# A change to a kernel

A Trainium2 kernel in Tile. Each change is traced through the code before it is run; then its result is given, and at the end why.

## The inputs

The reference program's inputs, by name, type and shape:

~~~text
x: float32 [4, 512, 512]
ctx_1024: float32 [4, 512, 256]
mask_BxS2_bf1: bool [4, 512]
L0_attn_Wq_w: float32 [512, 512]
L0_attn_Wq_b: float32 [512]
L0_attn_Wk_w: float32 [32, 512]
L0_attn_Wk_b: float32 [32]
L0_attn_Wv_w: float32 [32, 512]
L0_attn_Wv_b: float32 [32]
L0_xattn_Wq: float32 [128, 256]
L0_xattn_bq: float32 [128]
L0_xattn_Wk: float32 [128, 256]
L0_xattn_bk: float32 [128]
L0_ffn_gate_up_packed: int32 [2816, 64]
L0_ffn_gate_up_scales: float16 [4, 2816]
L0_ffn_down_packed: int32 [512, 176]
L0_ffn_down_scales: float16 [11, 512]
L1_attn_Wqkv_w: float32 [1536, 512]
L1_attn_Wqkv_b: float32 [1536]
L1_attn_out_w: float32 [512, 512]
L1_attn_out_b: float32 [512]
L1_xattn_Wq: float32 [512, 2048]
L1_xattn_Wk: float32 [256, 1024]
L1_xattn_Wv: float32 [256, 1024]
L1_xattn_Wo: float32 [2048, 512]
L1_ffn_Wr: float32 [32, 512]
L1_ffn_U: float32 [32, 512, 16]
L1_ffn_V: float32 [32, 16, 512]
L1_ffn_attr: float32 [32, 32]
L1_ffn_Wa: float32 [1, 32]
~~~

## The kernel

This version passes the check below. Parts that the changes do not touch are left out, as marked.

~~~python
import heapq
import math
from contextlib import ExitStack, nullcontext
import concourse.bass as bass
import concourse.tile as tile
from concourse import mybir
from concourse.masks import make_identity
from concourse._compat import with_exitstack
F32 = mybir.dt.float32
F32R = mybir.dt.float32r
F16 = mybir.dt.float16
BF16 = mybir.dt.bfloat16
# ... lines 13 to 18 left out
P = 128
NB = 4
S = 512
D = 512
QT = S // P
KC = D // P
NH = 16
HD = 32
# ... lines 27 to 29 left out
FI = 1408
NI = FI // P
XH = 128
# ... lines 33 to 38 left out
WBUFS = 11
START = 45.0
# ... lines 41 to 46 left out
BANKS = {"mm": 8}
Y = "mm", "mm", "mm", "mm"
TAGS = {"pj": "mm", "st": "mm", "sc": "mm", "acc": "mm"}
# ... lines 50 to 67 stand in the diff
DEBUG = None
W0, W1, WV, WO = 5.0, 0, 0, 0
ACT_EARLY = False
LEAD_FF = 8.0
M0 = 96
class View:
    def __init__(self, tile, ops=()):
        self.tile, self.ops = tile, ops
    def _op(name):
        return lambda self, *a, **k: View(self.tile, self.ops + ((name, a, k),))
# ... lines 78 to 80 left out
        got = self.tile.real()
# ... lines 82 to 85 left out
        got = self.tile.dtype
        for name, a, _ in self.ops:
            got = a[0] if name == "bitcast" else got
        return got
    def box(self):
        got = [(0, n) for n in self.tile.shape]
        for name, a, _ in self.ops:
            if name == "bitcast":
                continue
            if name == "__getitem__":
                for d, i in enumerate(a[0] if isinstance(a[0], tuple) else a):
                    if isinstance(i, slice):
                        lo, hi, _ = i.indices(self.tile.shape[d])
                    else:
                        lo, hi = i, i + 1
# ... lines 101 to 105 left out
        self.shape, self.dtype, self.make, self.key, self.cap = shape, dtype, make, key, cap
        self.got, self.seen, self.slot = None, [], None
# ... lines 108 to 111 left out
class Pool_:
    def __init__(self, pool, bufs, n):
        self.pool, self.bufs, self.n = pool, bufs, n
    def tile(self, shape, dtype, **k):
        tag = k.get("tag") or k["name"]
        def make(slot):
            where = {} if slot is None else {"tag": f"{tag}.{slot}", "bufs": 1}
            return self.pool.tile(list(shape), dtype, name=k["name"], **where)
        return View(Tile_(shape, dtype, make, (self.n, tag), k.get("bufs", self.bufs)))
class Task:
    def __init__(self, n, engine):
        self.n, self.engine, self.calls, self.preds, self.tiles = n, engine, [], {}, {}
        self.time = self.delay = self.columns = 0.0
class Recorder:
    def __init__(self):
# ... lines 127 to 138 stand in the diff
        if beside and last and last.engine == "tensor" and outs[0].tile in last.tiles:
            t = last
        else:
            t = Task(len(self.tasks), engine)
            self.tasks.append(t)
        t.calls.append((name, a, k))
        if engine == "tensor":
            n, (lo, hi) = width(outs[0]), ins[0].box()[0]
            if name == "transpose":
                n = n * (2 if ins[0].dtype() == F32 else 1)
            else:
                n = n * (4 if ins[0].dtype() == F32 else 1)
# ... lines 151 to 161 stand in the diff
                        t.preds[u] = True
                    inside = all(q <= p and s <= r for (p, s), (q, r) in zip(b, box))
                    if not (w and inside):
# ... lines 165 to 170 stand in the diff
    def __getattr__(self, name):
        return lambda *a, **k: self.rec.add(self.engine, name, a, k)
def width(v):
    n = 1
    for lo, hi in v.box()[1:]:
        n *= hi - lo
    return n
def cost(engine, name, outs, ins, k, nth):
    n = width((outs or ins)[0])
    narrow = any(v.dtype() in (U8, U16, F16, BF16) for v in (outs or ins)[:1])
    if engine == "sync" or name == "dma_start":
        lo, hi = (outs or ins)[0].box()[0]
        return 0.65, n * (hi - lo) * (2 if narrow else 4) / 360e3
    if engine == "tensor":
        f = ins[-1].dtype() == F32
        if name == "transpose":
            return n * (2 if f else 1) / 2400 + 0.0027, 0
        if nth > 1 or f:
            n = n / 2400 * (4 if f else 1)
            return n + 0.025 * nth + (nth - 1) // 4 * n, 0
        return n / 2400 * (1 if n >= 256 else 4) + 0.0027, 0
    if ins:
        n = min(n, width(ins[0])) if name in ("reciprocal", "transpose") else max(n, width(ins[0]))
    extra = sum(width(v) == 1 for v in ins[1:]) + (k.get('accum_out') is not None) * 0
    if engine == "gpsimd":
        if name == "memset":
            return 0.04 + n * 0.00083, 0
        return 0.95 if n < 64 else 0.17 + n * 0.00206, 0
    if engine == "scalar":
        accum = k.get("accum_out") is not None
        return 0.05 + n * 0.00083 + 0.093 * max(extra, accum) + 0.135 * accum, 0
    if name == "reciprocal":
        return 0.067 + n * 0.00625, 0
    if name in ("scalar_tensor_tensor", "tensor_scalar"):
        extra = 0.06 * extra
    else:
        extra = 0
    sb = all(v.tile.key[0] != "ps" for v in ins)
    if name in ("tensor_scalar", "tensor_copy") and sb or narrow:
        fast = narrow and name == "tensor_scalar"
        return 0.067 + extra + n * (0.00026 if fast else 0.00053), 0
    return 0.065 + extra + n * 0.00105, 0
LATENCY = {
    "tensor": {"vector": 0.2, "scalar": 0.2, "gpsimd": 0.23},
    "vector": {"vector": 0.13, "tensor": 0.22, "scalar": 0.17, "gpsimd": 0.16, "sync": 0.1},
    "scalar": {"scalar": 0.14, "tensor": 0.22, "vector": 0.13, "gpsimd": 0.17, "sync": 0.1},
    "gpsimd": {"gpsimd": 0.1, "tensor": 0.22, "vector": 0.07, "scalar": 0.08, "sync": 0.1},
# ... lines 218 to 223 stand in the diff
    for t in tasks:
        t.next = []
    for t in tasks:
        for p in t.preds:
            p.next.append(t)
    best = None
    for n in range(ROUNDS + 1):
        done = run(tasks, False)
# ... lines 232 to 238 stand in the diff
            break
# ... lines 240 to 247 stand in the diff
def run(tasks, back):
    for n, t in enumerate(tasks):
        t.n = n
        t.left = len(t.next if back else t.preds)
# ... lines 252 to 255 left out
    for t in tasks:
        for tile in t.tiles:
            if tile.cap:
                if not tile.users:
                    tile.end = 0.0
                    tag = tags.setdefault(
                        tile.key,
                        {"n": 0, "lo": 0, "got": set(), "free": [(0.0, i) for i in range(tile.cap)], "wait": []},
# ... lines 264 to 267 left out
    free = dict.fromkeys(("tensor", "vector", "scalar", "gpsimd", "sync"), 0.0 if back else 1.3)
    dma = {"free": 0.0, "ends": []}
    count = {}
    if not back:
        for n in range(WARM):
            k = int(free["tensor"] / TICK)
            count[k] = count.get(k, 0) + 4 * P
            free["tensor"] += 4 * P / 2400 * (1 if count.get(k - 1, 0) >= ENTRY else 2) + 0.0027
    future = {e: [] for e in free}
    ready = {e: [] for e in free}
    events, due = [], set()
    tiled = [False]
    def wake(t, e):
        ev = max(t, free[e]), e
        if ev not in due:
# ... lines 283 to 313 stand in the diff
                tile.live = True
                tile.slot = heapq.heappop(tag["free"])[1]
                tag["got"].add(tile.at)
                while tag["lo"] in tag["got"]:
                    tag["got"].remove(tag["lo"])
                    tag["lo"] += 1
                for e in tag["wait"]:
                    wake(now, e)
                tag["wait"] = []
        t.start = now
        t.end = now + t.time
        if t.engine == "tensor" and tiled[0] and not t.tiled:
# ... lines 326 to 328 left out
        if t.engine == "tensor" and not back:
            left, at = 1.0, now + t.end - t.start - t.time
            while left > 1e-9:
                k = int(at / TICK)
                time = t.time * (1 if count.get(k - 1, 0) >= ENTRY else 2)
# ... lines 334 to 338 left out
        free[t.engine] = t.end
# ... lines 340 to 345 left out
        for tile in t.tiles:
            if tile.cap:
                tile.users -= 1
                tile.end = max(tile.end, t.end)
                if not tile.users:
                    heapq.heappush(tile.tag["free"], (tile.end + SLOT, tile.slot))
                    for e in tile.tag["wait"]:
                        wake(tile.end + SLOT, e)
                    tile.tag["wait"] = []
# ... lines 355 to 359 left out
    for t in tasks:
        if not t.left:
            arm(t)
    done = []
    while events:
        now, e = heapq.heappop(events)
        due.remove((now, e))
        if now < free[e]:
            continue
        while future[e] and future[e][0][0] <= now:
            _, n, t = heapq.heappop(future[e])
            heapq.heappush(ready[e], (n, t))
# ... lines 372 to 385 stand in the diff
    assert len(done) == len(tasks), (len(done), len(tasks))
    return done
@with_exitstack
def decoder_kernel(ctx: ExitStack, tc: tile.TileContext, a: dict, out: bass.AP):
# ... lines 390 to 394 left out
    base = pool("base", None)
    small = pool("small", 4)
    wp = pool("weights", WBUFS)
    tp_ = pool("tiles", TBUFS)
    dram = pool("scratch", None, space=bass.MemoryType.DRAM)
    ps = pool("ps", 1, space=PSUM)
    x = base.tile([P, NB * QT, D], F32, name="x")
    for t in range(QT):
        nc.sync.dma_start(x[:, t, :], a["x"][0, t * P : (t + 1) * P, :])
    cols = base.tile([P, 19], F32, name="cols")
# ... lines 405 to 413 stand in the diff
    nc.vector.tensor_copy(identr, ident)
    ones = base.tile([P, HD], F32, name="ones")
    nc.gpsimd.memset(ones, 1.0)
    mhalf = base.tile([P, QT], F32, name="mhalf")
    nc.gpsimd.memset(mhalf, -0.5)
    shift = base.tile([P, 1], I32, name="shift")
    nc.gpsimd.iota(shift, pattern=[[0, 1]], base=0, channel_multiplier=1)
    nc.vector.tensor_scalar(shift, shift, 3, 2, ALU.bitwise_and, ALU.logical_shift_left)
    nc.vector.tensor_scalar(shift, shift, 12, None, ALU.bitwise_xor)
    desc_i = base.tile([P, NS], I32, name="desc_i")
    nc.gpsimd.iota(desc_i, pattern=[[-1, NS]], base=NS, channel_multiplier=0)
    desc = base.tile([P, NS], F32, name="desc")
# ... lines 426 to 434 left out
    def put(t0, t1, fns):
        for j, fn in enumerate(fns):
            clock["n"] += 1
            heapq.heappush(plan, (t0 + (t1 - t0) * (j + 0.5) / len(fns), clock["n"], fn))
    def after(dt, fn):
        put(clock["now"] + dt, clock["now"] + dt, [fn])
    def urgent(n):
        return tc.high_priority(n) if n else nullcontext()
    def f32(t):
        return t.bitcast(F32)
    def T(dt=F32, shape=(P, S), name="t"):
        return tp_.tile(list(shape), dt, tag="t", name=name)
    def pair(shape=(P, S), name="p"):
        return T(F32R, shape, name + "h"), T(F32R, shape, name + "l")
    def psum(tag):
        tag = TAGS.get(tag, tag)
        return ps.tile([P, S], F32, tag=tag, name=tag, bufs=BANKS[tag])
    def mm(dst, pairs, start=True, stop=True):
        for i, (l, r) in enumerate(pairs):
            nc.tensor.matmul(
                dst, lhsT=l, rhs=r, start=start and i == 0, stop=stop and i == len(pairs) - 1
            )
    def three(dst, pairs, start=True, stop=True):
        got = []
        for (lh, ll), (rh, rl) in pairs:
            got += [(lh, rh), (lh, rl), (ll, rh)]
# ... lines 461 to 472 stand in the diff
          with urgent(UL):
            if bias is None:
                nc.vector.tensor_tensor(lo, src, f32(hi), ALU.subtract)
            else:
                nc.vector.scalar_tensor_tensor(lo, src, bias, f32(hi), ALU.add, ALU.subtract)
        after(dt, high)
# ... lines 479 to 486 stand in the diff
        nc.vector.tensor_tensor(x[:, t, :], x[:, t, :], src, ALU.add)
    tok = lambda t: slice(t * P, (t + 1) * P)
    ALL = slice(None)
    stored, early = {}, []
    def split_weight(key, src, cols, keep=True, act=False):
        w = wp.tile([P, 2, S], F32R, tag="w", name="w")
        st = T(name="ws")
        nc.sync.dma_start(st if cols is None else st.rearrange("p (c o) -> p c o", c=cols), src)
        split_sbuf((w[:, 0, :], w[:, 1, :]), st, 3.5, act)
        if keep:
            stored[key] = dram.tile([P, 2, S], F32R, name=f"scr_{len(stored)}")
            after(8, lambda: nc.sync.dma_start(f32(stored[key]), f32(w)))
        return w
    def weight(t, key, src, cols=None, keep=False):
# ... lines 501 to 514 stand in the diff
        return w.rearrange("(c p) o -> p c o", p=P)
    def block_turn(tiles, got):
        tr, dr = [None] * 2, [None] * 2
        def turn(t):
            for j in range(2):
                if t == 0:
                    tr[j] = wp.tile([P, 2 * S], F32, tag="w", name="tr")
# ... lines 522 to 532 left out
        def back(k):
# ... lines 534 to 547 left out
    def layernorm_T(t0, t1, b, on_act=0, blocks=False):
        st = {"hT": [None] * KC, "h": [None] * QT}
        def stats(t):
            if t == 0:
                st["mv"] = small.tile([P, QT, 2], F32, name="mv")
            s6 = small.tile([P, 6], F32, name="s6")
            nc.vector.bn_stats(s6, x[:, b * QT + t, :])
            nc.vector.bn_aggr(st["mv"][:, t, :], s6)
        def rstd():
            var = small.tile([P, QT], F32, name="var")
            nc.vector.tensor_scalar(var, st["mv"][:, :, 1], LN_EPS, None, ALU.add)
            st["rstd"] = small.tile([P, QT], F32, name="rstd")
            inv_sqrt(st["rstd"], var)
            if on_act:
                st["nb"] = small.tile([P, QT], F32, name="nb")
                nc.vector.scalar_tensor_tensor(
                    st["nb"], st["mv"][:, :, 0], -1.0, st["rstd"], ALU.mult, ALU.mult
# ... lines 565 to 587 stand in the diff
                nc.tensor.transpose(tp[:, tok(t)], st["h"][t][:, c * P : (c + 1) * P], ident)
            st["hT"][c] = pair(name="hT")
            split(st["hT"][c], tp)
# ... lines 591 to 593 left out
        put(t0, m, [lambda t=t: stats(t) for t in range(QT)])
        put(m, m, [rstd])
# ... lines 596 to 614 left out
    def project(t0, t1, w, hT, n, done, tag="pj"):
        pieces(t0, t1, n, lambda k: (w(k), at(hT[k])), done, tag)
    def pieces(t0, t1, n, operands, done, tag="pj", wide=False):
        got = {}
# ... lines 619 to 629 left out
        got = [T(F32R, name="stack") for _ in range(HG)]
# ... lines 631 to 651 left out
    def group(t0, per, u, keys, values, done, on_dve, lead):
        def score(h, t):
            if h == 0 and t == 0:
                u["nm"] = small.tile([P, QT, HG], F32, name="nm")
            sc = psum("sc")
            nc.tensor.matmul(
                sc, lhsT=u["qs"][h][0:M0, tok(t)], rhs=keys(h)[0:M0, :], start=True, stop=True
# ... lines 659 to 663 left out
        def maxima():
# ... lines 665 to 668 left out
            def turn():
                tag = TAGS.get("pj", "pj")
                tp = ps.tile([P, S], F32R, tag=tag, name="pjm", bufs=BANKS[tag])
# ... lines 672 to 688 left out
        def exps(k, h):
            st = psum("st")
            nc.tensor.matmul(
                st,
                lhsT=keys(h)[0 : M0 + 2, tok(k)],
# ... lines 694 to 697 left out
            pT = u["pT"][k, h] = T(name="pT")
            def exp():
                with urgent(UE):
                    nc.scalar.activation(pT, st, AF.Exp, scale=1.0 / math.sqrt(HD))
            after(0.3, exp)
            def add():
# ... lines 704 to 711 stand in the diff
            if k == 0:
                u["po"] = psum("acc")
            for h in range(HG):
                nc.tensor.matmul(
                    u["po"][h * HD : (h + 1) * HD, :],
                    lhsT=values(h, k),
                    rhs=u["pT"][k, h],
                    start=(k == 0),
                    stop=(k == QT - 1),
# ... lines 721 to 727 stand in the diff
            for n, row in enumerate(rows):
                for h in range(HG):
                    nc.tensor.matmul(
                        pd[h * HD : (h + 1) * HD, :],
# ... lines 732 to 736 left out
            done(u["oT"], pd)
# ... lines 738 to 761 left out
    for b in range(NB):
# ... lines 763 to 777 left out
        def energies(t, u=u):
            sc = psum("sc")
            three(sc, [(at(u["qk"][0], ALL, tok(t)), at(u["qk"][1]))])
            nm = small.tile([P, 1], F32, name="nmx")
            e = u["at"][t] = T(name="at")
            den = small.tile([P, 1], F32, name="den")
            rec = small.tile([P, 1], F32, name="rec")
            after(
                0.5, lambda: nc.vector.tensor_reduce(nm, sc, AX.X, ALU.max, negate=True)
            )
            after(
# ... lines 789 to 795 stand in the diff
                nc.tensor.transpose(tp[:, tok(t)], u["at"][t][:, k * P : (k + 1) * P], ident)
            aT = wp.tile([P, 2, S], F32R, tag="w", name="aT")
            split((aT[:, 0, :], aT[:, 1, :]), tp)
            mixing[b, k] = dram.tile([P, 2, S], F32R, name=f"mix_{b}_{k}")
# ... lines 800 to 802 left out
    now = START
    per = PER_L0
    wq0 = [weight(-24 + c, ("q0", c), a["wq0"][c * P : (c + 1) * P, :]) for c in range(KC)]
    wkv = weight(-25, "kv0", chunks(a["wkv0"]), KC)
    for b in range(NB):
# ... lines 808 to 810 left out
        def turn_values(kv=kv):
            pv = psum("pj")[:, 0 : QT * HD].rearrange("p (k e) -> p k e", k=QT)
# ... lines 813 to 833 left out
        for c in range(KC):
# ... lines 835 to 840 left out
            project(
                t0 - A0 * per - W0,
                t0 - A0 * per + W0,
                lambda k, c=c: wq0[k](slice(c * P, (c + 1) * P)),
                hT,
                KC,
                queries,
            )
# ... lines 849 to 855 stand in the diff
                    pdn = psum("pj")[:, 0 : QT * HG].rearrange("p (t h) -> p t h", t=QT)
                    for t in range(QT):
                        nc.tensor.transpose(pdn[:, t, :], d4[0:HG, tok(t)], ident[0:HG, 0:HG])
                    after(0.5, lambda: nc.vector.reciprocal(rd, pdn))
                def weighted_back():
                    pon = psum("pj")
                    for t in range(QT):
                        nc.tensor.transpose(pon[:, tok(t)], oT[:, tok(t)], ident)
                    on = T(name="on")
                    def over():
                        nc.vector.tensor_tensor(
                            on.rearrange("p (g e) -> p g e", e=HD),
                            pon.rearrange("p (g e) -> p g e", e=HD),
                            rd.rearrange("p t h -> p (t h)")
                            .unsqueeze(2)
                            .to_broadcast([P, QT * HG, HD]),
                            ALU.mult,
# ... lines 873 to 880 stand in the diff
                after(4.5, sums_back)
                after(4.6, weighted_back)
            group(
                t0, per, u, lambda h, kv=kv: kv["ks"], lambda h, k, kv=kv: kv["v"][:, k, :], turn_back, ADD0, BL0
            )
    now += 16 * per
    def dequant(i):
        w = wp.tile([P, 4 * S], U16, tag="w", name="dw")
        nc.sync.dma_start(w, a["fp4"][i].rearrange("h k o -> h (k o)").unsqueeze(1).to_broadcast([HD, 4, 4 * S]))
        unpack(i, False, w[:, 0 : 2 * S], None)
        after(5, lambda: unpack(i, True, w[:, 2 * S : 3 * S], w[:, 3 * S : 4 * S].bitcast(F16)))
    def unpack(i, down, w, sc):
# ... lines 893 to 897 left out
        steps = [
# ... lines 899 to 902 left out
            lambda: dve.tensor_scalar(g, fb, 0.25, -0.25, ALU.min, ALU.add),
            lambda: dve.tensor_tensor(g, fb, g, ALU.add),
            lambda: dve.tensor_scalar(w, w, 0x8000, None, ALU.bitwise_and),
            lambda: dve.tensor_tensor(w, w, g.bitcast(U16), ALU.bitwise_or),
        ]
# ... lines 908 to 924 stand in the diff
    for b in range(NB):
        t0 = now + b * per
        aT = [None] * KC
        def load(k, aT=aT, b=b):
            w = wp.tile([P, 2, S], F32R, tag="w", name="aT")
            nc.sync.dma_start(f32(w), f32(mixing[b, k]))
            aT[k] = w[:, 0, :], w[:, 1, :]
        put(t0 - 0.9 * per, t0 - 0.3 * per, [lambda k=k, f=load: f(k) for k in range(KC)])
        hT = layernorm_T(t0 - 1.3 * per, t0 - 0.05 * per, b, NA["X0"])
        def mix(t, b=b, hT=hT, aT=aT):
            po = psum(("acc", "st")[t % 2])
            three(po, [(at(hT[c], ALL, tok(t)), at(aT[c])) for c in range(KC)])
# ... lines 937 to 949 stand in the diff
            sq = T(name="sq")
            nc.scalar.activation(sq, ys[t], AF.Square, accum_out=ss[:, t : t + 1])
        def root():
            ms = small.tile([P, QT], F32, name="ms")
            nc.vector.tensor_scalar(ms, ss, 1.0 / D, RMS_EPS / 256, ALU.mult, ALU.add)
            inv_sqrt(rr, ms)
        def add(t):
            xt = x[:, b * QT + t, :]
            nc.vector.scalar_tensor_tensor(xt, ys[t], rr[:, t : t + 1], xt, ALU.mult, ALU.add)
        for t in range(QT):
            after(1 + t, lambda t=t: square(t))
            after(8 + t, lambda t=t: add(t))
        after(6, root)
    ff0 = now
    for b in range(NB):
        per = PER_F1
# ... lines 966 to 972 stand in the diff
            def silu(pg, st=st):
                st["g"] = T(name="sg")
                nc.scalar.activation(st["g"], pg, AF.Silu, scale=4.0)
            def times(pu, st=st):
# ... lines 977 to 989 stand in the diff
                way = EVAC[c]
                if way == "A":
# ... lines 992 to 998 stand in the diff
                after(0.4, scaled)
                if c == KC - 1:
                    if EVAC.count("A") == 2:
# ... lines 1002 to 1008 stand in the diff
                t0,
# ... lines 1010 to 1023 stand in the diff
        put(t, t, [lambda i=i: dequant(i)])
    per = PER_L1
    now += GAP_L1
    bias_row = {}
    def load_bias():
        bias_row["t"] = T(name="outb")
        nc.sync.dma_start(bias_row["t"], a["outb"].to_broadcast([P, D]))
    put(now - 3.2 * per, now - 3.2 * per, [load_bias])
    for b in range(NB):
        tb = now + 4 * b * per - (A1 + 0.2) * per
# ... lines 1034 to 1040 stand in the diff
                tb + (0.9 + 0.1 * c) * per,
                ("v1", c),
                a["wqkv1"][c * P : (c + 1) * P, 2 * D : 3 * D],
                keep=True,
            )
            for c in range(KC)
        ]
# ... lines 1048 to 1054 stand in the diff
                tv - (WV if b else 0),
                tv + (WV if b else 0),
                KC,
                lambda c, k=k, hT=hT, wv=wv: (at(hT[c], ALL, tok(k)), wv[c]()),
                lambda pv, k=k, f=values: f(pv, k),
            )
        oT = []
        for c in range(KC):
            t0 = now + (4 * b + c) * per
            u = {}
            for j in range(2):
                n0 = j * D + c * P
# ... lines 1067 to 1091 left out
            def normalise(w, pd, c=c, oT=oT):
                rd = T(name="rdT")
                on = T(name="on")
# ... lines 1095 to 1118 left out
        for t in range(QT):
            to = te + 0.7 * per * (t + 0.5) / QT
            pieces(
# ... lines 1122 to 1125 left out
                lambda po, t=t, b=b: add_to_x(b * QT + t, po),
# ... lines 1127 to 1130 left out
    for b in range(NB):
# ... lines 1132 to 1141 left out
        for g in range(4):
# ... lines 1143 to 1170 left out
            def values(k, kv=kv, cT=cT, wv=wv, b=b):
                pv = psum("pj")[:, 0 : 2 * XH]
                three(
                    pv,
                    [
                        (at(cT[c], ALL, tok(k)), wv(slice(c * 2 * XH, (c + 1) * 2 * XH)))
                        for c in range(CC)
                    ],
                )
                if k % 2 == 0:
# ... lines 1181 to 1187 stand in the diff
            for i in range(4):
                h = 4 * g + i
                t0 = tg + i * per
                wq = weight(
# ... lines 1192 to 1194 left out
                    KC,
                    keep=True,
                )
                u = {"pe": [None] * QT, "pT": [None] * QT}
# ... lines 1199 to 1209 left out
                def score(t, u=u, kv=kv, i=i, mk=mk):
                    sc = psum("sc")
# ... lines 1212 to 1214 left out
                    nc.vector.tensor_tensor_reduce(
                        pe, sc, mk["b"], -1.0, 3e38, ALU.add, ALU.min, nm
                    )
                    nms = small.tile([P, 1], F32, name="nmsc", bufs=6)
                    nc.vector.tensor_scalar(nms, nm, 1.0 / math.sqrt(XH), None, ALU.mult)
                    den = small.tile([P, 1], F32, name="denc", bufs=6)
                    nc.scalar.activation(
                        pe, pe, AF.Exp, bias=nms, scale=-1.0 / math.sqrt(XH), accum_out=den
                    )
                    u["den", t] = den
                def scale(t, u=u):
# ... lines 1226 to 1232 stand in the diff
                        u["po"] = psum("acc")
                    n0 = (i // 2) * XH
                    three(
                        u["po"],
                        [(at(kv["v"][k // 2], ALL, k % 2, slice(n0, n0 + XH)), at(u["pT"][k]))],
# ... lines 1238 to 1240 left out
                    if k == QT - 1:
                        o = pair(name="o")
                        split(o, u["po"])
                        oT.append(o)
# ... lines 1245 to 1262 left out
            def project_out(t, b=b, oT=oT, wo=wo):
                po = psum("pj")
# ... lines 1265 to 1281 left out
        nc.scalar.activation(az, az, AF.Exp, scale=-1.0)
# ... lines 1283 to 1297 left out
    def wide(t1):
# ... lines 1299 to 1306 left out
    def reduced(src, op):
        dst = small.tile([P, QT], F32, tag="red", name="red", bufs=8)
# ... lines 1309 to 1314 left out
    for b in range(NB):
# ... lines 1316 to 1328 left out
        def gates(u=u):
# ... lines 1330 to 1332 left out
            sc = slots("scn")
# ... lines 1334 to 1366 left out
        def turn(c, u=u):
            tp = psum("st")
# ... lines 1369 to 1372 left out
        def outer(t, u=u, b=b):
            po = psum("pj")
            three(po, [(at(u["gT"][c], ALL, tok(t)), wrv[c]()) for c in range(KC)])
            res = T(name="res")
            nc.vector.scalar_tensor_tensor(
                res, po, u["gt"][:, t : t + 1], x[:, b * QT + t, :], ALU.mult, ALU.add
            )
            nc.sync.dma_start(out[b, t * P : (t + 1) * P, :], res)
# ... lines 1381 to 1383 left out
    first = {}
    for key, src, c in early:
# ... lines 1386 to 1396 left out
    done = arrange(nc.tasks)
# ... lines 1398 to 1407 left out
def _layout(i):
# ... lines 1409 to 1420 left out
    sc = i["L0_ffn_down_scales"].view(np.uint16)
    got = {
# ... lines 1423 to 1426 left out
        "cols": np.concatenate(
            [
                column(i["L0_attn_Wq_b"]),
                column(np.concatenate([kb, kb, kb, i["L0_attn_Wv_b"]])),
# ... lines 1431 to 1434 left out
            axis=1,
        ),
        "outb": i["L1_attn_out_b"][None],
        "wq0": i["L0_attn_Wq_w"].T,
# ... lines 1439 to 1445 stand in the diff
        "xwk1": i["L1_xattn_Wk"],
        "xwv1": i["L1_xattn_Wv"],
        "xwo1": i["L1_xattn_Wo"],
        "wr1": i["L1_ffn_Wr"].T,
        "wu1": i["L1_ffn_U"].transpose(1, 0, 2).reshape(D, NS * R),
        "wrv1": i["L1_ffn_V"].reshape(NS * R, D),
        "attr": np.concatenate([i["L1_ffn_attr"].reshape(-1), i["L1_ffn_Wa"].reshape(-1)])[None],
    }
    return {k: np.ascontiguousarray(v) for k, v in got.items()}
# ... lines 1455 to 1468 left out
~~~

## The check

Each version is built for the chip and then run in the instruction-level simulator with its race detector on. The run must end, and the outputs must be finite and agree with the reference within bounds. A version can fail by a data race, a semaphore race, a deadlock, NaN or inf, wrong values, a read of memory that it has not written, or a refusal by the build. The simulator fills memory that was never written with NaN and refuses most reads of bytes that still belong to an earlier tile. Tile gives a tile its slot at its first write; tiles of one tag take their slots in the order in which the code first writes them, while other ready work may be reordered; a deadlock over slots is found when the kernel is built.

## Change 1, to the kernel above

~~~diff
--- before.py
+++ after.py
@@ -50,18 +50,19 @@
 LN0, LN1 = 1.5, 1.5
 SUMS = 6.5
 WG = 1
-OUT1 = 2.4
+OUT1 = 3.0
 UM, UE, UH, UL = 0, 0, 0, 0
 ROUNDS = 4
 TRACE = []
 WARM = 24
 LOOK = {"tensor": 99999, "vector": 99999, "scalar": 99999, "gpsimd": 99999, "sync": 99999}
 T_X0, PER_A0 = 10.0, 60.0
-NA = {"L0": 0, "X0": 0, "FF": 0, "L1": 0, "X1": 0, "R1": 0}
+NA = {"L0": 4, "X0": 4, "FF": 0, "L1": 0, "X1": 0, "R1": 0}
 EARLY = "v1", "qk1", "o1"
 ACT_JIT = True
 EVAC = "AA01"
 DT = 6
+NT = 2
 VIA, DS = (0, 0, 1), 6
 DV = {"FF": (0, 1, 2, 3), "L1": (0, 1, 2, 3), "X1": (0, 1, 2, 3), "R1": (0, 1, 2)}
 PIN = "tensor", "vector", "scalar", "gpsimd", "sync"
@@ -127,12 +128,15 @@
         self.tasks = []
         for e in ("tensor", "vector", "scalar", "gpsimd", "sync"):
             setattr(self, e, RecordedEngine(self, e))
+    def either(self, *ways):
+        self.add(*ways[0])
+        t = self.tasks[-1]
+        for engine, name, a, k in ways[1 : FLEX]:
+            outs, ins = operands(name, a, k)
+            t.ways.append((engine, cost(engine, name, outs, ins, k, 1)[0], [(name, a, k)]))
+            self.touch(t, ins, [])
     def add(self, engine, name, a, k):
-        outs = [v for v in (a[0], k.get("accum_out")) if isinstance(v, View)]
-        if name == "tensor_tensor_reduce":
-            outs.append(a[-1])
-        ins = [v for v in a[1:] + tuple(k.values()) if isinstance(v, View)]
-        ins = [v for v in ins if not any(v is o for o in outs)]
+        outs, ins = operands(name, a, k)
         q0, q1 = outs[0].box()[0] if outs else (0, 0)
         last = self.tasks[-1] if self.tasks else None
         beside = name == "matmul" and q1 - q0 == HD and ins[0].dtype() == F32
@@ -151,11 +155,14 @@
             t.columns += n * (hi - lo) / P
         t.tiled = engine == "tensor" and beside
         t.time, t.delay = cost(engine, name, outs, ins, k, len(t.calls))
+        t.ways = [(engine, t.time, t.calls)]
+        self.touch(t, ins, outs)
+    def touch(self, t, ins, outs):
         for views, w in ((ins, False), (outs, True)):
             for v in views:
                 t.tiles[v.tile] = True
                 box, keep = v.box(), []
-                assert w or v.tile.seen or v.tile.key[1] == "ident", (v.tile.key, name)
+                assert w or v.tile.seen or v.tile.key[1] == "ident", (v.tile.key, t.calls)
                 for b, u, uw in v.tile.seen:
                     meet = all(p < r and q < s for (p, s), (q, r) in zip(b, box))
                     if meet and (w or uw) and u is not t:
@@ -165,6 +172,12 @@
                         keep.append((b, u, uw))
                 keep.append((box, t, w))
                 v.tile.seen = keep
+def operands(name, a, k):
+    outs = [v for v in (a[0], k.get("accum_out")) if isinstance(v, View)]
+    if name == "tensor_tensor_reduce":
+        outs.append(a[-1])
+    ins = [v for v in a[1:] + tuple(k.values()) if isinstance(v, View)]
+    return outs, [v for v in ins if not any(v is o for o in outs)]
 class RecordedEngine:
     def __init__(self, rec, engine):
         self.rec, self.engine = rec, engine
@@ -218,6 +231,7 @@
     "sync": {"tensor": 0.1, "vector": 0.1, "scalar": 0.0, "gpsimd": 0.1},
 }
 SLOT = 0.25
+FLEX, LAZY = 9, 0.5
 TICK, ENTRY = 3.4134, 3060
 MODE = 0.087
 def arrange(tasks):
@@ -232,7 +246,7 @@
         span = max(t.end for t in done)
         TRACE.append(round(span, 1))
         if best is None or span < best[0]:
-            best = span, done, [(t.start, t.end) for t in done], [
+            best = span, done, [(t.start, t.end, t.engine, t.calls) for t in done], [
                 (tile, tile.slot) for t in done for tile in t.tiles
             ]
         if n == ROUNDS:
@@ -240,8 +254,8 @@
         tasks = sorted(done, key=lambda t: -t.end if t.engine != "sync" else -t.start - t.time)
         done = run(tasks, True)
         tasks = sorted(done, key=lambda t: -t.start - t.time)
-    for t, (t.start, t.end) in zip(best[1], best[2]):
-        pass
+    for t, was in zip(best[1], best[2]):
+        t.start, t.end, t.engine, t.calls = was
     for tile, slot in best[3]:
         tile.slot = slot
     return best[1]
@@ -283,31 +297,39 @@
             due.add(ev)
             heapq.heappush(events, ev)
     def arm(t):
-        est = 0.0
-        if back:
-            for p in t.next:
-                est = max(est, p.end + LATENCY[t.engine].get(p.engine, 0.0))
-            if t.engine == "sync":
-                est += 1.55 + t.delay
-        else:
-            for p in t.preds:
-                est = max(est, p.end + LATENCY[p.engine].get(t.engine, 0.0))
-        heapq.heappush(future[t.engine], (est, t.n, t))
-        wake(est, t.engine)
-    def room(t, now):
+        for engine, _, _ in t.ways:
+            est = 0.0
+            if back:
+                for p in t.next:
+                    est = max(est, p.end + LATENCY[engine].get(p.engine, 0.0))
+                if engine == "sync":
+                    est += 1.55 + t.delay
+            else:
+                for p in t.preds:
+                    est = max(est, p.end + LATENCY[p.engine].get(engine, 0.0))
+            heapq.heappush(future[engine], (est, t.n, t))
+            wake(est, engine)
+    def room(t, now, e):
+        first, time, _ = t.ways[0]
+        if e != first:
+            mine = next(w[1] for w in t.ways if w[0] == e)
+            if free[first] <= now or now + mine > free[first] + time * LAZY:
+                wake(max(now, free[first]) + 0.01, e)
+                return None
         for tile in t.tiles:
             if tile.cap and not tile.live:
                 tag = tile.tag
                 n = tile.at - tag["lo"] - sum(1 for g in tag["got"] if g < tile.at)
                 if len(tag["free"]) <= n:
-                    tag["wait"].append(t.engine)
+                    tag["wait"].append(e)
                     return None
                 at = tag["free"][0][0]
                 if at > now:
-                    wake(at, t.engine)
+                    wake(at, e)
                     return None
         return True
-    def take(t, now):
+    def take(t, now, e):
+        t.engine, t.time, t.calls = next(w for w in t.ways if w[0] == e)
         for tile in t.tiles:
             if tile.cap and not tile.live:
                 tag = tile.tag
@@ -372,14 +394,16 @@
         back_, got = [], None
         while ready[e]:
             n, t = heapq.heappop(ready[e])
-            if room(t, now):
+            if t.start is not None:
+                continue
+            if room(t, now, e):
                 got = t
                 break
             back_.append((n, t))
         for b in back_:
             heapq.heappush(ready[e], b)
         if got:
-            take(got, now)
+            take(got, now, e)
             done.append(got)
         elif future[e]:
             wake(future[e][0][0], e)
@@ -405,9 +429,9 @@
     nc.scalar.dma_start(cols, a["cols"])
     mask8 = base.tile([P, NB * QT], U8, name="mask8")
     nc.scalar.dma_start(mask8, a["mask_col"])
-    scales16 = base.tile([P, 2 * NI * KC], F16, name="scales16")
+    scales16 = base.tile([P, 2 * NI * KC + NI * NT], F16, name="scales16")
     nc.scalar.dma_start(scales16, a["gu_cols"])
-    scales = base.tile([P, 2 * NI * KC], F32, name="scales")
+    scales = base.tile([P, 2 * NI * KC + NI * NT], F32, name="scales")
     ident = base.tile([P, P], F32, name="ident")
     make_identity(real, ident.real())
     identr = base.tile([P, P], F32R, name="identr")
@@ -461,12 +485,23 @@
         mm(dst, got, start, stop)
     def at(pr, *ix):
         return pr[0][ix], pr[1][ix]
+    def copy(dst, src, *engines):
+        ways = {"scalar": "copy", "vector": "tensor_copy", "gpsimd": "tensor_copy"}
+        nc.either(*[(e, ways[e], (dst, src), {}) for e in engines])
+    def join(dst, l, r, op, *engines):
+        nc.either(*[(e, "tensor_tensor", (dst, l, r, op), {}) for e in engines])
+    def scaled_by(dst, src, s, *engines):
+        ways = {
+            "vector": ("vector", "tensor_scalar", (dst, src, s, None, ALU.mult), {}),
+            "scalar": ("scalar", "activation", (dst, src, AF.Copy), {"scale": s}),
+        }
+        nc.either(*[ways[e] for e in engines])
     def split(pr, src, bias=None, dt=0.3):
         hi, lo = pr
         def high():
           with urgent(UH):
             if bias is None:
-                nc.scalar.copy(hi, src)
+                copy(hi, src, "scalar", "vector")
             else:
                 nc.scalar.activation(hi, src, AF.Identity, bias=bias)
         def low():
@@ -479,8 +514,8 @@
         after(dt + 0.7, low)
     def split_sbuf(pr, src, dt, act=False):
         hi, lo = pr
-        after(dt, lambda: nc.scalar.copy(hi, src) if act else nc.vector.tensor_copy(hi, src))
-        after(dt + 0.8, lambda: nc.gpsimd.tensor_tensor(lo, src, f32(hi), ALU.subtract))
+        after(dt, lambda: copy(hi, src, *(("scalar", "vector") if act else ("vector", "scalar"))))
+        after(dt + 0.8, lambda: join(lo, src, f32(hi), ALU.subtract, "gpsimd", "vector"))
     def inv_sqrt(dst, src):
         nc.gpsimd.tensor_tensor(dst, src, mhalf, ALU.pow)
     def add_to_x(t, src):
@@ -501,14 +536,16 @@
         got = {}
         def load():
             if key in stored:
-                got["w"] = wp.tile([P, 2, S], F32R, tag="w", name="w")
+                got["w"] = wp.tile(stored[key].tile.shape, F32R, tag="w", name="w")
                 nc.sync.dma_start(f32(got["w"]), f32(stored[key]))
             else:
                 got["w"] = split_weight(key, src, cols, keep, act=ACT_JIT and keep)
         put(t, t, [load])
         if keep and key[0] in EARLY:
             early.append((key, src, cols))
-        def parts(sl=ALL):
+        def parts(sl=ALL, flat=False):
+            if flat:
+                return got["w"][:, sl]
             return got["w"][:, 0, sl], got["w"][:, 1, sl]
         return parts
     def chunks(w):
@@ -565,23 +602,13 @@
                 )
         def norm(t):
             h = st["h"][t] = T(name="h")
+            xt, rstd = x[:, b * QT + t, :], st["rstd"][:, t : t + 1]
+            mean = st["mv"][:, t, 0:1]
+            ways = [("vector", "tensor_scalar", (h, xt, mean, rstd, ALU.subtract, ALU.mult), {})]
             if t < on_act:
-                nc.scalar.activation(
-                    h,
-                    x[:, b * QT + t, :],
-                    AF.Identity,
-                    bias=st["nb"][:, t : t + 1],
-                    scale=st["rstd"][:, t : t + 1],
-                )
-                return
-            nc.vector.tensor_scalar(
-                h,
-                x[:, b * QT + t, :],
-                st["mv"][:, t, 0:1],
-                st["rstd"][:, t : t + 1],
-                ALU.subtract,
-                ALU.mult,
-            )
+                o = {"bias": st["nb"][:, t : t + 1], "scale": rstd}
+                ways.append(("scalar", "activation", (h, xt, AF.Identity), o))
+            nc.either(*ways)
         def turn(c):
             tp = psum("pj")
             for t in range(QT):
@@ -704,8 +731,8 @@
                 if k == 1:
                     u["acc"][h] = T(name="acc")
                 first = u["pT"][0, h] if k == 1 else u["acc"][h]
-                eng = nc.vector if k == QT - 1 and h < on_dve else nc.gpsimd
-                eng.tensor_tensor(u["acc"][h], first, pT, ALU.add)
+                order = ("vector", "gpsimd") if k == QT - 1 and h < on_dve else ("gpsimd", "vector")
+                join(u["acc"][h], first, pT, ALU.add, *order)
             if 0 < k < QT - 1 or k and on_dve >= 0:
                 after(1.0, add)
         def weigh(k):
@@ -721,7 +748,7 @@
                 )
             if k == QT - 1:
                 u["oT"] = T(name="oT")
-                after(0.9, lambda: nc.scalar.copy(u["oT"], u["po"]))
+                after(0.9, lambda: copy(u["oT"], u["po"], "scalar", "vector"))
         def sums():
             pd = psum("pj")
             rows = [u["acc"]] + [[u["pT"][QT - 1, h] for h in range(HG)]] * (on_dve < 0)
@@ -789,7 +816,7 @@
                 1.3, lambda: nc.scalar.activation(e, sc, AF.Exp, bias=nm, accum_out=den)
             )
             after(2.2, lambda: nc.vector.reciprocal(rec, den))
-            after(2.4, lambda: nc.vector.tensor_scalar(e, e, rec, None, ALU.mult))
+            after(2.4, lambda: scaled_by(e, e, rec, "vector", "scalar"))
         def turn(k, u=u, b=b):
             tp = psum("st")
             for t in range(QT):
@@ -849,7 +876,7 @@
             def turn_back(oT, pd, b=b, c=c):
                 dT = T(name="dT")
                 d4 = T(name="d4")
-                after(1.0, lambda: nc.scalar.copy(dT, pd))
+                after(1.0, lambda: copy(dT, pd, "scalar", "vector"))
                 after(1.6, lambda: nc.sync.dma_start(d4[0:HG, :], dT[0:P:HD, :]))
                 rd = small.tile([P, QT, HG], F32, name="rd")
                 def sums_back():
@@ -873,8 +900,8 @@
                         )
                     def add():
                         xc = x[:, b * QT : (b + 1) * QT, c * P : (c + 1) * P]
-                        nc.gpsimd.tensor_tensor(
-                            xc, xc, on.rearrange("p (t e) -> p t e", t=QT), ALU.add
+                        join(
+                            xc, xc, on.rearrange("p (t e) -> p t e", t=QT), ALU.add, "gpsimd", "vector"
                         )
                     after(0.8, over)
                     after(1.8, add)
@@ -908,17 +935,26 @@
         for k, step in enumerate(steps):
             after(5 + 0.9 * k, step)
         key = "dn" if down else "gu", i
-        stored[key] = dram.tile([P, 2, S], F32R, name=f"{key[0]}_{i}")
+        nt = NT * P if down else 0
+        wide = 2 * S - nt
+        stored[key] = dram.tile([P, wide], F32R, name=f"{key[0]}_{i}")
         r = {}
         def parts():
-            r["r"] = wp.tile([P, 2, S], F32R, tag="w", name="w")
+            r["r"] = wp.tile([P, wide], F32R, tag="w", name="w")
             if down:
                 v = T(name="dv")
-                dve.tensor_tensor(v, w.bitcast(BF16), sc, ALU.mult)
-                nc.scalar.copy(r["r"][:, 0, :], v)
-                nc.gpsimd.tensor_tensor(r["r"][:, 1, :], v, f32(r["r"])[:, 0, :], ALU.subtract)
+                hi, lo = r["r"][:, nt:S], r["r"][:, S:wide]
+                if nt < S:
+                    nc.vector.tensor_tensor(
+                        v[:, nt:S], w.bitcast(BF16)[:, nt:S], sc[:, nt:S], ALU.mult
+                    )
+                if nt:
+                    copy(r["r"][:, 0:nt], w.bitcast(BF16)[:, 0:nt], "scalar", "vector")
+                if nt < S:
+                    copy(hi, v[:, nt:S], "scalar", "vector")
+                    join(lo, v[:, nt:S], f32(hi), ALU.subtract, "gpsimd", "vector")
             else:
-                nc.scalar.copy(r["r"].rearrange("p j o -> p (j o)"), w.bitcast(BF16))
+                copy(r["r"], w.bitcast(BF16), "scalar", "vector")
         after(11, parts)
         after(13, lambda: nc.sync.dma_start(f32(stored[key]), f32(r["r"])))
     per = PER_X0
@@ -937,13 +973,20 @@
             after(2.4, lambda: add_to_x(b * QT + t, po))
         put(t0, t0 + per, [lambda t=t, f=mix: f(t) for t in range(QT)])
     now += NB * per + 2
-    def rms_add(b, y):
+    def rms_add(b, y, acc):
         ys = [T(name="y") for _ in range(QT)]
         for t in range(QT):
-            if t % 2:
-                nc.vector.tensor_copy(ys[t], y[t])
-            else:
-                nc.scalar.copy(ys[t], y[t])
+            order = ("vector", "scalar") if t % 2 else ("scalar", "vector")
+            if NT < KC:
+                copy(ys[t][:, NT * P : S], y[t], *order)
+            if NT and t % (KC // NT) == 0:
+                tp = psum("pj")
+            for c in range(NT):
+                n = (t % (KC // NT) * NT + c) * P
+                nc.tensor.transpose(tp[:, n : n + P], acc[c][:, tok(t)], ident)
+            if NT:
+                n = t % (KC // NT) * NT * P
+                copy(ys[t][:, 0 : NT * P], tp[:, n : n + NT * P], *order)
         ss = small.tile([P, QT], F32, name="ss")
         rr = small.tile([P, QT], F32, name="rr")
         def square(t):
@@ -966,7 +1009,7 @@
         tb = now
         now += NI * per + GAP_FF
         hT = layernorm_T(tb - 14, tb - 2, b, NA["FF"], b in DV["FF"])
-        y = {}
+        y, acc = {}, {}
         for i in range(NI):
             t0 = tb + i * per
             st = {}
@@ -977,13 +1020,13 @@
                 hm = T(name="hm")
                 nc.vector.tensor_tensor(hm, st["g"], pu, ALU.mult)
                 hs = st["hs"] = pair(name="hs")
-                after(1.0, lambda: nc.scalar.copy(hs[0], hm))
-                after(1.6, lambda: nc.gpsimd.tensor_tensor(hs[1], hm, f32(hs[0]), ALU.subtract))
+                after(1.0, lambda: copy(hs[0], hm, "scalar", "vector"))
+                after(1.6, lambda: join(hs[1], hm, f32(hs[0]), ALU.subtract, "gpsimd", "vector"))
             wgu = weight(t0 - LEAD_FF, ("gu", i), None)
             wd = weight(t0 + 1.6 * per - LEAD_FF, ("dn", i), None)
             def part(j, c, w=wgu, i=i, st=st, hT=hT, silu=silu, times=times):
                 p = psum(("sc", "pj")[c % 2])
-                vals = w(slice(c * P, (c + 1) * P))[j]
+                vals = w(slice(j * D + c * P, j * D + (c + 1) * P), True)
                 mm(p, [(vals, hT[c][0]), (vals, hT[c][1])])
                 n = (j * NI + i) * KC + c
                 s = scales[:, n : n + 1]
@@ -992,7 +1035,7 @@
                     st[j, c] = T(name="gu")
                 def scaled():
                     if way == "A":
-                        nc.scalar.activation(st[j, c], p, AF.Copy, scale=s)
+                        scaled_by(st[j, c], p, s, "scalar", "vector")
                     else:
                         to = st[j, int(way)]
                         nc.vector.scalar_tensor_tensor(to, p, s, to, ALU.mult, ALU.add)
@@ -1002,7 +1045,7 @@
                         one, two = (st[j, n] for n in range(KC) if EVAC[n] == "A")
                         after(
                             1.2,
-                            lambda: nc.gpsimd.tensor_tensor(one, one, two, ALU.add),
+                            lambda: join(one, one, two, ALU.add, "gpsimd", "vector"),
                         )
                     after(1.2, lambda: (silu, times)[j](st[j, 0]))
             put(
@@ -1010,14 +1053,32 @@
                 t0 + per,
                 [lambda j=j, c=c, f=part: f(j, c) for c in range(KC) for j in range(2)],
             )
-            def outer(t, i=i, st=st, w=wd, y=y):
-                if i == 0:
-                    y[t] = psum(Y[t])
-                three(y[t], [(at(st["hs"], ALL, tok(t)), w())], i == 0, i == NI - 1)
+            def outer(t, i=i, st=st, w=wd, y=y, acc=acc):
+                n = NT * P
+                if n < S:
+                    if i == 0:
+                        y[t] = psum(Y[t])[:, 0 : S - n]
+                    parts = w(slice(n, S), True), w(slice(S, 2 * S - n), True)
+                    three(y[t], [(at(st["hs"], ALL, tok(t)), parts)], i == 0, i == NI - 1)
+                if t < NT:
+                    p = psum("sc")
+                    vals = w(slice(t * P, (t + 1) * P), True)
+                    mm(p, [(vals, st["hs"][0]), (vals, st["hs"][1])])
+                    n = 2 * NI * KC + i * NT + t
+                    sc = scales[:, n : n + 1]
+                    def scaled():
+                        if i == 0:
+                            acc[t] = T(name="yT")
+                            scaled_by(acc[t], p, sc, "scalar", "vector")
+                        else:
+                            nc.vector.scalar_tensor_tensor(
+                                acc[t], p, sc, acc[t], ALU.mult, ALU.add
+                            )
+                    after(0.4, scaled)
             o = t0 + OUT1 * per
             put(o, o + per, [lambda t=t, f=outer: f(t) for t in range(QT)])
         f = tb + (NI + OUT1) * per + 0.1
-        put(f, f, [lambda b=b, y=y: rms_add(b, y)])
+        put(f + 1, f + 1, [lambda b=b, y=y, acc=acc: rms_add(b, y, acc)])
     ff_rest = ff0 + NI * per, now - 40
     for i in range(NI):
         t = DQ + (ff0 + NI * per - 45 - DQ) * i / NI
@@ -1034,7 +1095,7 @@
         hT = layernorm_T(tb - LN1 * per, tb, b, NA["L1"], b in DV["L1"])
         def add_bias(t, b=b):
             xt = x[:, b * QT + t, :]
-            nc.gpsimd.tensor_tensor(xt, xt, bias_row["t"], ALU.add)
+            join(xt, xt, bias_row["t"], ALU.add, "gpsimd", "vector")
         put(tb + 0.1 * per, tb + 2 * per, [lambda t=t, f=add_bias: f(t) for t in range(QT)])
         wv = [
             weight(
@@ -1048,7 +1109,7 @@
         v = {}
         def values(pv, k, v=v):
             v[k] = T(name="v")
-            nc.scalar.copy(v[k], pv)
+            copy(v[k], pv, "scalar", "vector")
         for k in range(QT):
             tv = tb + (1.35 + 0.65 * (k + 0.5) / QT) * per
             pieces(
@@ -1181,7 +1242,7 @@
                     kv["v"][k // 2] = pair((P, 2, 2 * XH), name="v")
                 vh, vl = at(kv["v"][k // 2], ALL, k % 2)
                 m = maskf[:, b * QT + k : b * QT + k + 1]
-                nc.scalar.activation(vh, pv, AF.Copy, scale=m)
+                scaled_by(vh, pv, m, "scalar", "vector")
                 nc.vector.scalar_tensor_tensor(vl, pv, m, f32(vh), ALU.mult, ALU.subtract)
             put(tg - 1.2 * per, tg + 0.2 * per, [lambda k=k, f=values: f(k) for k in range(QT)])
             oT = []
@@ -1226,7 +1287,7 @@
                     rec = small.tile([P, 1], F32, name="recc", bufs=6)
                     nc.vector.reciprocal(rec, u["den", t])
                     pe = u["pe"][t]
-                    nc.vector.tensor_scalar(pe, pe, rec, None, ALU.mult)
+                    scaled_by(pe, pe, rec, "vector", "scalar")
                 turns, aways, backs = block_turn(u["pe"], u["pT"])
                 def weigh(k, u=u, kv=kv, i=i, oT=oT):
                     if k == 0:
@@ -1439,7 +1500,13 @@
         "wkv0": np.concatenate([kw, kw, kw, i["L0_attn_Wv_w"].T], axis=1),
         "wx0": np.concatenate([i["L0_xattn_Wq"].T, i["L0_xattn_Wk"].T], axis=1),
         "fp4": np.concatenate([gu, dn, np.repeat(sc[:, None, None, :], HD, axis=1)], axis=2),
-        "gu_cols": i["L0_ffn_gate_up_scales"].reshape(KC, 2 * NI, P).transpose(2, 1, 0).reshape(P, -1),
+        "gu_cols": np.concatenate(
+            [
+                i["L0_ffn_gate_up_scales"].reshape(KC, 2 * NI, P).transpose(2, 1, 0).reshape(P, -1),
+                i["L0_ffn_down_scales"].reshape(NI, KC, P)[:, :NT].transpose(2, 0, 1).reshape(P, -1),
+            ],
+            axis=1,
+        ),
         "wqkv1": i["L1_attn_Wqkv_w"].T,
         "wout1": i["L1_attn_out_w"].T,
         "xwq1": i["L1_xattn_Wq"],
~~~

### Trace

1. Hunks in order.
 - Constants: OUT1 2.4 to 3.0; NA 4 for L0 and X0; new NT = 2.
 - Recorder: `either`, `touch`, `operands`; every task gets `t.ways`.
 - Scheduler: FLEX and LAZY; best order saves engine and calls; `arm`, `room`, `take` and the ready loop handle several engines per task.
 - `scales16` and `scales` widen by NI * NT = 22 columns.
 - Helpers `copy`, `join`, `scaled_by`; `split` and `split_sbuf` use them.
 - `weight`: tile shape follows the stored tensor; `parts` gets `flat`.
 - `norm` gets two ways.
 - Copies, joins and scalings in attention, turn_back, add_bias, values and scale become flexible.
 - `unpack`: stored tensors become flat [P, wide].
 - `rms_add`: half of each y comes through `acc` and PE transposes in a "pj" bank.
 - FFN: flat slices; `outer` computes 256 columns as before and 256 transposed with scaling afterwards; `rms_add` one unit later.
 - `gu_cols` gains the down scales.

2. Recorder. `either` does `self.add(*ways[0])`, then `t = self.tasks[-1]`. Could `add` have merged into an older task? Merging needs `last.engine == "tensor"` and a matmul, and no flexible way is one, so tasks[-1] is the new task. Alternative inputs pass through `self.touch(t, ins, [])`, so `nb` in `norm` becomes a predecessor even if the vector way wins. Outputs are identical between ways, so the first touch covers the writes. `u is not t` stops a self edge.

3. Scheduler. A task sits in the heaps of two engines; can it be taken twice? `if t.start is not None: continue` drops the second copy, and `take` sets `t.start = now`. The reset between the rounds is in left-out lines 252 to 255, so nothing is concluded from it. Costs and engine come from `next(w for w in t.ways if w[0] == e)`. Each task's ways name distinct engines, so heap keys (est, n) never tie within one heap and Task objects are not compared.

4. Can the alternative spin? When the first engine is idle, `wake(max(now, free[first]) + 0.01, e)` re-polls; time advances by 0.01, and polling ends when the first engine takes the task. If that engine lacks a slot, its own `tag["wait"]` entry wakes it. Only an already infeasible slot order would spin for ever. Replay restores `t.engine, t.calls` from the best round, so a task is issued with the call matching its engine.

5. Engine legality. Among the flexible calls, gpsimd is passed only to `join`. Calls: split_sbuf (st, hi, SBUF), pT sums, x plus `on`, v minus hi, hm minus hs, two "gu" tiles, x plus bias_row: all SBUF. The Trainium skill (PSUM) forbids GpSimd there; no `join` operand is `psum(...)`. PSUM sources go through `copy` and `scaled_by`, called with scalar and vector only. The vector joins' two SBUF inputs start at partition 0, so the quadrant hang of the VectorE page has no case.

6. Meaning of the two ways. `scaled_by`: tensor_scalar mult against Copy with scale s; both multiply by a [P,1]. `norm`: (x - mean) * rstd against Identity with scale rstd and bias nb = -mean * rstd; equal up to rounding. nb exists when on_act is 4 (`if on_act:`), and for on_act 0 the second way is not appended. For `vh`, whichever engine rounds it, vl is computed from `f32(vh)`, so the pair sums correctly.

7. unpack with down: nt = 256, wide = 768. Writes: r[:, 0:256] raw bf16 values, r[:, 256:512] hi, r[:, 512:768] lo. That is all 768 columns, so the store reads nothing unwritten. v is written at 256:512 and read only there. Gate/up: nt = 0, wide = 1024, r from 1024 bf16 elements. The load tile takes `stored[key].tile.shape`, so DMA shapes match; [P,2,S] keys still do. Tag "w" slots stay at the 4 KiB maximum.

8. Chained slices such as `w.bitcast(BF16)[:, 0:nt]` on w = dw[:, 1024:1536]: would `box` narrow to the wrong region? Its deciding lines 101 to 105 are left out. The emitted order must still keep the dequant steps before `parts`; for v's half, the old code used the unsliced view. This stays an unseen residue; Tile's own tracking follows the emitted order, so only a misordering by the recorder could hurt.

9. FFN slices. Gate/up: `slice(j * D + c * P, j * D + (c + 1) * P)`; j=1, c=3 gives 896:1024, formerly [:, 1, 384:512]. Same bytes. Down: `w(slice(256, 512), True)`, `w(slice(512, 768), True)` are hi and lo; `y[t] = psum(Y[t])[:, 0:256]` matches the width. i=0 start, i=10 stop; each y has its own bank, so no other first_mm clears it.

10. Transposed half: for t = 0, 1, vals = columns t*128..; out [128 columns, 512 tokens] = vals.T @ hs, both hi and lo. It fills one bank. Weights are 4-bit values, so a single F32R operand loses nothing visible. Scale column 2*NI*KC + i*NT + t: 88 + 0 for i=0,t=0; 88 + 11 for i=5,t=1; 88 + 21 last, within 110. Host layout `reshape(NI, KC, P)[:, :NT].transpose(2, 0, 1)` gives column i*NT + t at partition p: scale of output column t*128 + p. Right.

11. Factor: the old v was w * sc with raw scales. Are the `scales` raw too? The conversion line is left out, but `scale=4.0` at Silu and `RMS_EPS / 256` fit raw scales: up and down each a quarter, product 1/16, squared 1/256. So both halves of y share the factor.

12. acc: i=0 writes `acc[t]`, later i add in place, in recorded order. The last `scaled` is recorded at o + 0.375*per + 0.4, and `rms_add` at o + per + 1.1. Since 0.625*per + 0.7 > 0, transposes see the last sum.

13. rms_add: t=0 new tp, transposes to 0:128 and 128:256; t=1 to 256:384, 384:512; t=2 a new tp. Copies take 0:256 for even t and 256:512 for odd. ys[t] is thus fully written: 0:256 from tp, 256:512 from y[t]. Token blocks: acc[c][:, tok(t)] transposed gives token rows, column block c. Right.

14. Could PE write tp 256:512 while scalar reads 0:256 of the same bank? The Trainium skill (PSUM) makes that a collision per bank and quadrant. Tile serializes any two engines on one bank within a tensor, and follows emitted order, so no cycle arises. Transposes set no wrong sums since each overwrites its columns.

15. Banks: eight "mm". Old y holds four; the next batch may open up to four more before the copies, yet the y copies need no bank, so the old ones drain. T slots: two acc and longer-lived hs add pressure; TBUFS is left out, so the sum cannot be formed, and the list scheduler places slots in a feasible order, asserts, or spins as in step 4.

16. Ordering with layer 1: rms additions come about 0.6*per + 1 later. Batch 3's layer-1 statistics are placed 12 per after batch 0's start, and batches 0 to 2 finish their FFN a whole FFN batch earlier or more. No read of x moves ahead of its addition.

17. Space: 132 bytes in scales plus a small nb tag; growth is negligible.

18. Weighing: no printed line gives a certain fault. The riskiest new access is the transpose of `acc` into shared bank tp with two evacuating engines; recorded order and Tile's bank tracking close it. Residues are slot pressure in tag "t" and unseen scheduler lines. The forecast is a pass.

Verdict before the run: it passes the check (chance of passing: 77 in 100).

### Result

The version passed the check.

## Why change 1 passed

A near version read memory that it had not written, or went out of bounds:

~~~text
RuntimeError: Attempt to read data for sbuf tensor nb_167 (id: 35) accessed memory that's uninitialized
~~~

From that version to this one:

~~~diff
--- before.py
+++ after.py
@@ -135,4 +135,5 @@
             outs, ins = operands(name, a, k)
             t.ways.append((engine, cost(engine, name, outs, ins, k, 1)[0], [(name, a, k)]))
+            self.touch(t, ins, [])
     def add(self, engine, name, a, k):
         outs, ins = operands(name, a, k)
@@ -156,9 +157,11 @@
         t.time, t.delay = cost(engine, name, outs, ins, k, len(t.calls))
         t.ways = [(engine, t.time, t.calls)]
+        self.touch(t, ins, outs)
+    def touch(self, t, ins, outs):
         for views, w in ((ins, False), (outs, True)):
             for v in views:
                 t.tiles[v.tile] = True
                 box, keep = v.box(), []
-                assert w or v.tile.seen or v.tile.key[1] == "ident", (v.tile.key, name)
+                assert w or v.tile.seen or v.tile.key[1] == "ident", (v.tile.key, t.calls)
                 for b, u, uw in v.tile.seen:
                     meet = all(p < r and q < s for (p, s), (q, r) in zip(b, box))
~~~

The weak place is `norm`. Its first way is the vector `tensor_scalar`, which reads `mean` and `rstd`. Its second, `(h, xt, AF.Identity)` on scalar, reads `rstd` and also `st["nb"]`, which the first never names. The order is rebuilt from `t.preds`, and preds come only from views that are touched. In `either`, `self.touch(t, ins, [])` registers the inputs of each further way on the same task, so the task waits for the `scalar_tensor_tensor` that fills `nb`, whichever engine `take` picks. It also puts `nb` in `t.tiles`, so its slot is counted as used until this task ends.

The near version lacks that call: the marking loop stood inside `add`, reached for `ways[0]` only. Its run stopped with `Attempt to read data for sbuf tensor nb_167 (id: 35) accessed memory that's uninitialized`. Likely the scalar `activation` of `norm` was issued ahead of the write of `nb`; the message names the tensor, not the reader. The rule comes from the check and the message: most reads of a tile must follow a write of the same bytes through that tile in the emitted order. Other flexible calls have the same inputs in each way, so only `norm` needed the extra edge.

On a chip. No chip run of this version is shown, and a pass in the simulator leaves that open.

The trace in hindsight. The forecast was right. Step 2 decided it: it names `nb` as a predecessor through `self.touch(t, ins, [])`, the line the near version lacks. Step 18 ranks another access, the transposes into `tp`, as riskiest; the near run points to `nb`. Step 16 is loose: "Batch 3's layer-1 statistics are placed 12 per after batch 0's start" holds only from batch 0's own statistics; counted from `now` it misses the lead: `tb` subtracts `(A1 + 0.2) * per`, and the statistics start more than LN1 = 1.5 `per` earlier still. Step 14's "Transposes set no wrong sums" holds because `tp` is only overwritten. Steps 8, 11 and 15 rest on left-out lines (`box`, the scales conversion, TBUFS), and step 3 leaves the reset unseen; the pass settles these for the simulator only.

To carry over. When a recorder lets a scheduler choose between instructions for one task, check that the inputs of every alternative, not only of the first, become dependencies and tile uses of that task.
